# A change to a kernel

A Trainium2 kernel in raw Bass. Each change is traced through the code before it is run; then its result is given, and at the end why.

## The inputs

The reference program's inputs, by name, type and shape:

~~~text
L0_attn_x: float32 [4, 1024, 256]
L0_attn_Wq: float32 [256, 256]
L0_attn_bq: float32 [256]
L0_attn_Wk: float32 [256, 64]
L0_attn_bk: float32 [64]
L0_attn_Wv: float32 [256, 64]
L0_attn_bv: float32 [64]
L0_attn_Wc: float32 [64, 64]
L0_attn_We: float32 [64, 64]
L0_attn_Wo: float32 [256, 256]
L0_attn_bo: float32 [256]
L0_attn_gamma: float32 [256]
L0_attn_beta: float32 [256]
L0_ffn_W_r: float32 [256, 256]
L0_ffn_W_k: float32 [256, 256]
L0_ffn_W_v: float32 [256, 256]
L0_ffn_mu_r: float32 [256]
L0_ffn_mu_k: float32 [256]
~~~

## The kernel

This version passes the check below. Parts that the changes do not touch are left out, as marked.

~~~python
from contextlib import ExitStack
import numpy as np
import concourse.bass as bass
from concourse import mybir
P = 128
ALU = mybir.AluOpType
ACT = mybir.ActivationFunctionType
F32 = mybir.dt.float32
F32R = mybir.dt.float32r
AX_X = mybir.AxisListType.X
LN_EPS = 1e-5
DEN_EPS = 1e-6
def build(nc, x, wq, bq, wk, bk, wv, bv, wc, we, wo, bo, gamma, beta, w_r, w_k, w_v, mu_r, mu_k, out):
    NB, S, D = x.shape
    NC = S // P
    KD = D // P
    G, HD = 4, 16
    KV = G * HD
    HALF = P // 2
    T = NB * P
    XBUF, SLOTS = 3, 6
# ... lines 22 to 24 left out
    with ExitStack() as ctx:
        def sb(name, *shape):
            return ctx.enter_context(nc.sbuf_tensor(name, [P, *shape], F32))
        def pair(name, *shape):
            return [sb(f"{name}{i}", *shape) for i in range(2)]
        def sem(name):
            return ctx.enter_context(nc.semaphore(name))
        def bank(name, *shape):
            return ctx.enter_context(nc.psum_tensor(name, [P, *shape], F32))
        def flat(t):
            names = "abcd"[:len(t.shape) - 1]
            return t[:] if len(names) == 1 else t[:].rearrange(f"p {' '.join(names)} -> p ({' '.join(names)})")
        def view(t, start, *shape):
            part = flat(t)[:, start:start + int(np.prod(shape))]
# ... lines 39 to 42 left out
        x0, x1, x2 = bank("ps_x0", 512), bank("ps_x1", 512), bank("ps_x2", 512)
        z0, z1, z2, z3 = (ps_z[:, g, :] for g in range(G))
# ... lines 45 to 50 left out
        neg_one, neg_half, ln_eps = sb("neg_one", NB), sb("neg_half", NB), sb("ln_eps", NB)
        wait_carrier = sb("wait_carrier", 1)
        wc_in, we_in, bkv_col = sb("wc_in", 64), sb("we_in", 64), sb("bkv_col", 2)
        wcT, cewe = sb("wcT", 64), sb("cewe", KV)
        wkv_sb, bkv_bc = sb("wkv_sb", KD, 2 * KV), sb("bkv_bc", 2 * KV)
        bq_col, neg_bq, bq_1 = sb("bq_col", 2), sb("neg_bq", 2), sb("bq_1", 2)
        gamma_bc, beta_bc, bo_bc = sb("gamma_bc", D), sb("beta_bc", D), sb("bo_bc", D)
        mu_r_col, mu_k_col = sb("mu_r_col", KD), sb("mu_k_col", KD)
        wq_sb, wo_sb = sb("wq_sb", KD, 2, P), sb("wo_sb", 2, D)
        wrT, wkT, wvT = sb("wrT", KD, D), sb("wkT", KD, D), sb("wvT", KD, D)
# ... lines 61 to 66 stand in the diff
        kb, ek, kf = sb("kb", NB, KV), sb("ek", NB, KV), sb("kf", NB, G, 2, HD)
# ... lines 68 to 74 stand in the diff
        probs = pair("probs", G, 2 * P)
        oT = pair("oT", 2, NB, P)
        ka_p, wv_p = ([ctx.enter_context(nc.sbuf_tensor(f"{name}_{part}", [P, *shape], F32R)) for part in ("high", "low")]
                      for name, shape in (("ka", (2, T)), ("wv", (KD, D))))
        s_kd = sem("kf_doubled")
# ... lines 80 to 86 stand in the diff
        stats1, mv1, rstd1 = sb("stats1", NB, 6), sb("mv1", NB, 2), sb("rstd1", NB)
        neg_mean1, nbias1 = sb("neg_mean1", NB), sb("nbias1", NB)
        s_nb1, s_n1 = sem("nbias1_ready"), sem("y_scaled")
# ... lines 90 to 96 stand in the diff
        wk_in, wv_in = view(k_act, 2 * D + 2 * P, KD, KV), view(k_act, 2 * D + 2 * P + KD * KV, KD, KV)
        c_in, bias_in = sem("compression_weights_in"), sem("kv_biases_in")
        kv_in, q_in, ffn_w_in, rows_in = sem("kv_weights_in"), sem("q_weights_in"), sem("ffn_weights_in"), sem("rows_in")
        wq_ready, out_stored, x_loaded = sem("wq_ready"), [sem(f"out_stored{i}") for i in range(2)], [sem(f"x_loaded{i}") for i in range(XBUF)]
        pool_link, pool_const, dve_const, bias_lhs = sem("pool_link"), sem("pool_const"), sem("dve_const"), sem("bias_lhs")
        prep_ps, prep_sb, ffn_w_ps, ffn_w_sb = sem("prep_ps"), sem("prep_sb"), sem("ffn_weights_ps"), sem("ffn_weights_ready")
        s_st0, s_rs0, s_nb0, s_a, s_xb, s_ab = (
# ... lines 104 to 111 stand in the diff
            sem("prod_ready"), sem("den_ps"), sem("rden_ready"), sem("rdenbc_ps"), sem("rdenbc_ready"))
        s_sc, s_pr, s_o, s_oT = sem("scores_ps"), sem("probs_ready"), sem("o_ps"), sem("oT_ready")
        s_y_ps, s_y, s_st1, s_rs1, s_t, s_x2 = (
            sem("y_ps"), sem("y_ready"), sem("stats1_done"), sem("rstd1_done"), sem("t_ready"), sem("x2_ready"))
        s_st2, s_rs2, s_nb2, s_z = sem("stats2_done"), sem("rstd2_done"), sem("nbias2_ready"), sem("z_ready")
        s_zT_ps, s_zcar, s_zT, s_dz, s_xk, s_xr = (
            sem("zT_ps"), sem("zshift_ready"), sem("zT_ready"), sem("dz_ready"), sem("xk_ready"), sem("xr_ready"))
        s_vl, s_gl = sem("last_v_ps"), sem("last_gated")
        s_var = sem("first_variance_ready")
        s_last, s_lastp, s_den = sem("last_out_ready"), sem("last_out_ready_pool"), sem("den_ready")
        s_k_ps, s_rl, s_ka, s_r_ps, s_th, s_v_ps, s_gt, s_out = (
            sem("k_ps"), sem("relu_ready"), sem("kact_ready"), sem("r_ps"), sem("tanh_ready"), sem("v_ps"),
            sem("gated_ready"), sem("out_ready"))
        LAST = NC - 1
# ... lines 126 to 136 left out
                      for g in range(G)]
        row_loads += [(dst[:], v.rearrange("(k p) -> p k", p=P)) for v, dst in ((mu_r, mu_r_col), (mu_k, mu_k_col))]
# ... lines 139 to 144 stand in the diff
            def load(n):
                if n >= XBUF:
                    sp.wait_ge(s_xb, n - XBUF + 1)
                    sp.wait_ge(s_a, 4 * (n - XBUF) + 4)
                sp.dma_start(x_in[n % XBUF][:], chunk_at(x, n)).then_inc(x_loaded[n % XBUF], 16)
            def store(m):
                for i in range(2):
                    if m < LAST:
                        sp.wait_ge(s_out, 2 * m + i + 1)
                    else:
# ... lines 155 to 161 stand in the diff
                    sp.dma_start(dst, src).then_inc(kv_in, 16)
                for dst, src in bias_loads:
                    sp.dma_start(dst, src).then_inc(bias_in, 16)
                load(1)
                for dst, src in ffn_loads:
                    sp.dma_start(dst, src).then_inc(ffn_w_in, 16)
                for dst, src in row_loads:
                    sp.dma_start(dst, src).then_inc(rows_in, 16)
# ... lines 170 to 179 left out
        def _(pool):
            PL = nc.gpsimd
            links = [0]
            def link(ins):
                links[0] += 1
                ins.then_inc(pool_link, 1)
                pool.wait_ge(pool_link, links[0])
            def rstd(dst, mv, done, value):
                PL.tensor_tensor(dst[:], mv[:, :, 1], ln_eps[:], ALU.add).then_inc(done, 1)
                pool.wait_ge(done, value)
                PL.tensor_tensor(dst[:], dst[:], neg_half[:], ALU.pow).then_inc(done, 1)
            def scale_and_bias(n, mv, neg_mean, dst, nbias, stats_done, done, bias_done):
                pool.wait_ge(stats_done, 8 * n + 8)
                PL.tensor_tensor(neg_mean[:], mv[:, :, 0], neg_one[:], ALU.mult).then_inc(bias_done, 1)
# ... lines 194 to 196 left out
                PL.tensor_tensor(nbias[:], neg_mean[:], dst[:], ALU.mult).then_inc(bias_done, 1)
            def norm_x(n):
# ... lines 199 to 204 stand in the diff
                    pool.wait_ge(s_x2, 4 * m)
                rstd(rstd1, mv1, s_rs1, 2 * m + 1)
            def scale_residual(m):
                for b in range(NB + 1):
                    if b < NB:
                        pool.wait_ge(s_n1, b + 1)
                        PL.tensor_tensor(y_tok[:, b, :], y_tok[:, b, :], gamma_bc[:], ALU.mult).then_inc(s_t, 1)
# ... lines 212 to 219 left out
            def add_bo(n):
# ... lines 221 to 223 left out
                PL.tensor_tensor(abo_tok[n % 2][:], a_tok[n % 2][:], bo_bc[:].unsqueeze(1).to_broadcast([P, NB, D]),
                                 ALU.add).then_inc(s_ab, 1)
            def add_beta(n):
                if n >= 2:
                    pool.wait_ge(s_x2, 4 * n - 4)
                pool.wait_ge(x_loaded[n % XBUF], x_value(n))
                PL.tensor_tensor(xb_tok[n % 2][:], x_in[n % XBUF][:], beta_bc[:].unsqueeze(1).to_broadcast([P, NB, D]),
                                 ALU.add).then_inc(s_xb, 1)
            def denominator_terms(n):
                pool.wait_ge(s_ks, 4 * n + 4)
# ... lines 234 to 241 stand in the diff
                    if m >= 1:
                        pool.wait_ge(s_xr, 2 * m - 1 + k)
                    PL.tensor_tensor(dz[:, k], zT[:, k, :, 1:P + 1], zT[:, k, :, 0:P], ALU.subtract).then_inc(s_dz, 1)
# ... lines 245 to 264 stand in the diff
                    if m >= 0:
                        scale_and_bias(m, mv1, neg_mean1, rstd1, nbias1, s_st1, s_rs1, s_nb1)
                        scale_residual(m)
                    else:
                        pool.wait_ge(s_kf, 2 * n + 2)
                    if m < 0:
                        add_bo(n)
                        add_beta(n)
                        pool.wait_ge(wr_split, 1)
                        PL.tensor_tensor(wr_p[1][:], wrT[:], wr_p[0][:].bitcast(F32), ALU.subtract).then_inc(wr_split, 1)
# ... lines 275 to 284 left out
            def finale(c):
# ... lines 286 to 291 left out
                for h in range(2):
                    rows = slice(2 * h, 2 * h + 2)
                    pool.wait_ge(s_st2, 8 * c + 4 * h + 4)
                    if h == 0:
                        pool.wait_ge(s_z, 4 * c)
                    PL.tensor_tensor(neg_mean2[:, rows], mv2[:, rows, 0], neg_one[:, rows], ALU.mult).then_inc(s_nb2, 1)
                    PL.tensor_tensor(rstd2[:, rows], mv2[:, rows, 1], ln_eps[:, rows], ALU.add).then_inc(s_rs2, 1)
                    pool.wait_ge(s_rs2, 2 * c + 2 * h + 1)
                    PL.tensor_tensor(rstd2[:, rows], rstd2[:, rows], neg_half[:, rows], ALU.pow).then_inc(s_rs2, 1)
                    pool.wait_ge(s_rs2, 2 * c + 2 * h + 2)
                    pool.wait_ge(s_nb2, 2 * c + 2 * h + 1)
                    PL.tensor_tensor(nbias2[:, rows], neg_mean2[:, rows], rstd2[:, rows], ALU.mult).then_inc(s_nb2, 1)
                finish(f)
# ... lines 305 to 312 stand in the diff
                                  pattern=[[-1, P]], channel_multiplier=1))
            link(PL.memset(head_cols[:], 1.0))
            link(PL.affine_select(out=head_cols[:], in_=head_cols[:], compare_op=ALU.is_ge, fill=0.0, base=0,
                                  pattern=[[P, 2], [-HD, 32]], channel_multiplier=1))
            link(PL.affine_select(out=head_cols[:], in_=head_cols[:], compare_op=ALU.is_ge, fill=0.0, base=HD - 1,
# ... lines 318 to 323 stand in the diff
                rows = slice(2 * h, 2 * h + 2)
                pool.wait_ge(s_var, h + 1)
                PL.tensor_tensor(rstd0[:, rows], rstd0[:, rows], neg_half[:, rows], ALU.pow).then_inc(s_rs0, 1)
            PL.tensor_tensor(neg_mean0[:], mv0[:, :, 0], neg_one[:], ALU.mult).then_inc(s_nb0, 1)
            pool.wait_ge(s_rs0, 2)
            pool.wait_ge(s_nb0, 1)
            PL.tensor_tensor(nbias0[:], neg_mean0[:], rstd0[:], ALU.mult).then_inc(s_nb0, 1)
            norm_x(1)
            link(PL.memset(causal[:], 1.0))
# ... lines 333 to 337 left out
            for b in range(NB):
                rows = head_rows[32 * b:32 * b + 32, :, :].rearrange("p a (n d) -> p a n d", d=HD)
# ... lines 340 to 357 left out
        def _(pe):
# ... lines 359 to 374 left out
            def queries(n, a, bk_):
                for k in range(KD):
                    last = mm(bk_[:, :], wq_sb[:, k, a, :], aT[:, k, :], start=(k == 0), stop=(k == KD - 1))
                last.then_inc(s_q_ps, 1)
# ... lines 379 to 387 left out
            def keys_transposed(n):
# ... lines 389 to 391 left out
                for b in range(NB):
                    last = tr(x2[:, b * P:(b + 1) * P], kf[:, b, :, :, :], ident[:])
                last.then_inc(s_kT_ps, 1)
            def state_increments(n):
                pe.wait_ge(s_vh, n + 1)
                if n:
                    pe.wait_ge(s_qf, 2 * n + 1)
                for b in range(NB):
                    for g in range(G):
                        last = mm(x0[32 * g:32 * g + 32, 32 * b:32 * b + 32], kf[:, b, g, :, :],
# ... lines 402 to 409 stand in the diff
                last.then_inc(s_den_ps, 1)
            def spread_reciprocals(n, banks):
                pe.wait_ge(s_rden, n + 1)
                for a in range(2):
                    for b in range(NB):
                        rows = slice(32 * b, 32 * b + 32)
                        last = mm(banks[b][:, a * P:(a + 1) * P], head_rows[rows, a, :], rden[rows, :],
                                  start=True, stop=True, skip_group_check=True)
                last.then_inc(s_rb_ps, 1)
            def scores(c, b):
# ... lines 420 to 428 left out
                for u in range(2):
                    for g in range(G):
                        rows, t0 = slice(32 * g, 32 * g + 32), b * P + HALF * u
# ... lines 432 to 435 left out
            def outputs(c, b):
# ... lines 437 to 442 left out
                for u in range(2):
                    slot, t0 = (2 * c + u) % SLOTS, b * P + HALF * u
                    for g in range(G):
                        rows = slice(32 * g, 32 * g + 32)
# ... lines 447 to 473 left out
            def mix_r(m, i, bk_):
                pe.wait_ge(s_xr, 2 * m + 2)
                for b in (2 * i, 2 * i + 1):
                    for k in range(KD):
# ... lines 478 to 492 stand in the diff
            def mix_v(m, i, bk_):
                pe.wait_ge(s_ka, 2 * m + 2)
                for b in (2 * i, 2 * i + 1):
                    for k in range(KD):
                        last = mm(bk_[:, (b % 2) * D:(b % 2 + 1) * D], k_act[:, k, b * P:(b + 1) * P], wvT[:, k, :],
# ... lines 498 to 567 left out
            def first_full_step(c, n, m):
# ... lines 569 to 572 left out
                transpose_z(0, x0, x2)
                pe.wait_ge(s_pr, 8 * c + 2)
                spread_reciprocals(c, (z0, z1, z2, z3))
                pe.wait_ge(s_y, 2 * m + 1)
                out_projection(m, 1, x1)
                scores(c, 1)
                pe.wait_ge(s_zT, 2)
                keys_values(n)
# ... lines 581 to 589 stand in the diff
                pe.wait_ge(wq_split, 2)
                query_parts(n, 0, x0)
                if f >= 0:
                    pe.wait_ge(s_th, 2 * f + 1)
                elif m >= 0:
# ... lines 595 to 597 left out
                query_parts(n, 1, x1)
# ... lines 599 to 635 left out
            def finale(c):
# ... lines 637 to 675 left out
                transpose_z(c, x0, x2)
                pe.wait_ge(s_gt, 2 * f + 1)
                mix_v_parts(m, 0, x1)
# ... lines 679 to 681 left out
                mix_k(c, 0, z0)
                pe.wait_ge(s_rl, 2 * m + 2)
# ... lines 684 to 692 stand in the diff
            pe.wait_ge(pool_link, 2)
            keep_busy(10)
# ... lines 695 to 698 left out
            for i, w in enumerate((wk_in, wv_in)):
                for k in range(KD):
                    last = tr(z1[0:64, i * D + k * P:i * D + (k + 1) * P], w[:, k, :], ident[:])
# ... lines 702 to 741 left out
        def _(act):
            AC = nc.scalar
            def copy(dst, src, **kw):
                return AC.activation(dst, src, ACT.Copy, **kw)
            def a_out(n, k):
                if n >= 1:
                    act.wait_ge(s_q_ps, 2 * n)
                act.wait_ge(s_aT_ps, 2 * n + k + 1)
                copy(aT[:, k, :], (x2, x0)[k][:, :]).then_inc(s_aT, 1)
            def keys(n):
# ... lines 752 to 764 stand in the diff
            def values(n):
                act.wait_ge(s_kv, 2 * n + 2)
                if n >= 2:
                    act.wait_ge(s_o, 4 * n - 4)
                for j in range(2):
                    for u in range(2):
                        copy(v_pad[n % 2][HALF * j:HALF * j + HALF, :, u, :, j, :],
                             v_half[HALF * u:HALF * u + HALF, :, 1, :].rearrange("p b (g d) -> p b g d", d=HD)
                             ).then_inc(s_vp, 1)
# ... lines 774 to 779 stand in the diff
                    for j in range(2):
                        copy(state[:, (2 * n + 1 + u) % SLOTS, :, j, :], tail[n % 2][:, :, u, :],
                             scale=row_mask[:, j:j + 1]).then_inc(s_state, 1)
            def keys_transposed(n):
# ... lines 784 to 786 left out
                for j in range(2):
                    copy(kfT[n % 2][:, :, j, :], x2[:, :].rearrange("p (r s) -> p r s", s=HALF),
                         scale=row_mask[:, j:j + 1]).then_inc(s_kT, 1)
            def reciprocals(n):
                act.wait_ge(s_rb_ps, n + 1)
# ... lines 792 to 797 stand in the diff
                if n >= 2:
                    act.wait_ge(s_aT_ps, 2 * n - 2)
                    act.wait_ge(s_ab, n - 1)
                for b in rows:
                    AC.activation(a_tok[n % 2][:, b, :], x_in[n % XBUF][:, b, :], ACT.Identity, bias=nbias0[:, b:b + 1],
                                  scale=rstd0[:, b:b + 1]).then_inc(s_a, 1)
            def normalise_y(m):
                act.wait_ge(s_nb1, 2 * m + 2)
                for b in range(NB):
                    AC.activation(y_tok[:, b, :], y_tok[:, b, :], ACT.Identity, bias=nbias1[:, b:b + 1],
                                  scale=rstd1[:, b:b + 1]).then_inc(s_n1, 1)
            def normalise_z(m):
# ... lines 810 to 812 left out
                for b in range(NB):
                    if m == LAST and b == 2:
                        act.wait_ge(s_nb2, 2 * m + 4)
                    AC.activation(z_tok[:, b, :], x2_tok[m % 3][:, b, :], ACT.Identity, bias=nbias2[:, b:b + 1],
                                  scale=rstd2[:, b:b + 1]).then_inc(s_z, 1)
            def shift_z(m, bk0, bk1):
# ... lines 819 to 822 left out
                for k, bk_ in ((0, bk0), (1, bk1)):
                    act.wait_ge(s_zT_ps, 2 * m + k + 1)
                    copy(zT[:, k, :, 1:P + 1], bk_[:, :].rearrange("p (b t) -> p b t", b=NB)).then_inc(s_zT, 1)
            def channel_k(m, n, bk_, parts=False):
# ... lines 827 to 829 left out
                AC.activation(k_act[:, n, :], bk_[:, :], ACT.Relu).then_inc(s_rl, 1)
                act.wait_ge(s_rl, 2 * m + n + 1)
                AC.activation(k_act[:, n, :], k_act[:, n, :], ACT.Square).then_inc(s_ka, 1)
# ... lines 833 to 838 stand in the diff
                    act.wait_ge(s_out, 2 * m - 1 + i)
                AC.activation(tanh_r[:, i, :], bk_[:, :], ACT.Tanh, scale=0.5).then_inc(s_th, 1)
            def step(c):
                n, m, f = c + 1, c - 1, c - 2
                if f >= 1:
                    shift_z(f, x0, x1)
# ... lines 845 to 848 left out
                if f == 0:
                    normalise_z(0)
                    shift_z(0, x0, x2)
                if c == 0:
                    act.wait_ge(ffn_w_ps, 1)
# ... lines 854 to 872 stand in the diff
                if c == 0:
                    act.wait_ge(ffn_w_sb, 1)
# ... lines 875 to 883 stand in the diff
                    keys_transposed(n)
                state_blocks(n)
# ... lines 886 to 891 stand in the diff
                    act.wait_ge(ffn_w_ps, 3)
                    copy(flat(wvT), x1[:, :], scale=0.5).then_inc(ffn_w_sb, 1)
                    act.wait_ge(ffn_w_sb, 3)
                    copy(flat(wv_p[0]), flat(wvT)).then_inc(wv_split, 1)
                if m >= 1:
                    normalise_z(m)
            def finale(c):
# ... lines 899 to 904 left out
                shift_z(m, x0, x2)
                gate_r(f, 0, z2)
                gate_r(f, 1, z3)
                channel_k(m, 0, z0, True)
                channel_k(m, 1, z1, True)
                normalise_z(c)
# ... lines 911 to 919 stand in the diff
                gate_r(c, 1, z3)
            with nc.allow_non_contiguous_dma(reason="bias and mixing vectors, one element a partition"):
# ... lines 922 to 926 left out
            copy(wcT[0:64, :], z0[0:64, 0:64])
            copy(wkvT[0:64, :, :].rearrange("p i n -> p (i n)"), z1[0:64, :]).then_inc(prep_sb, 1)
# ... lines 929 to 950 left out
            for j in range(2):
                copy(kfT[0][:, :, j, :], x2[:, :].rearrange("p (r s) -> p r s", s=HALF),
                     scale=row_mask[:, j:j + 1]).then_inc(s_kT, 1)
# ... lines 954 to 960 left out
        def _(dve):
            V = nc.vector
# ... lines 963 to 976 left out
            def keys_values(n, parts=(0, 1)):
                dve.wait_ge(s_kv_ps, n + 1)
                if n >= 1:
                    dve.wait_ge(s_vp, 4 * n)
                    dve.wait_ge(s_dS_ps, n)
                kv = x0[:, :].rearrange("p (b n) -> p b n", b=NB)
                bias = bkv_bc[:].unsqueeze(1).to_broadcast([P, NB, 2 * KV])
                if 0 in parts:
                    V.tensor_tensor(kb[:], kv[:, :, 0:KV], bias[:, :, 0:KV], ALU.add).then_inc(s_kv, 1)
                if 1 in parts:
# ... lines 987 to 994 stand in the diff
                                           op0=ALU.add, op1=ALU.max).then_inc(s_kf, 2 if n else 1)
            def queries(n, a, bk_):
                dve.wait_ge(s_eq, 2 * n + a + 1)
                V.scalar_tensor_tensor(out=qf[n % 2][:, a, :], in0=bk_[:, :], scalar=bq_1[:, a:a + 1],
                                       in1=eq[:, a, :], op0=ALU.add, op1=ALU.max).then_inc(s_qf, 1)
# ... lines 1000 to 1006 stand in the diff
                                         ALU.mult, ALU.add).then_inc(s_ks, 1)
            def states(n):
                dve.wait_ge(s_dS_ps, n + 1)
# ... lines 1010 to 1026 stand in the diff
                dve.wait_ge(s_sc, 8 * c + 2 * b + 2)
                V.tensor_tensor(probs[b % 2][:].rearrange("p g (r s) -> p g r s", s=HALF),
                                ps_z[:, :, 0:2 * P].rearrange("p g (r s) -> p g r s", s=HALF),
                                causal[:].unsqueeze(1).unsqueeze(1).to_broadcast([P, G, 4, HALF]),
                                ALU.mult).then_inc(s_pr, 2)
# ... lines 1032 to 1041 left out
            def add_residual(m, i, bk_):
                if i == 0:
                    dve.wait_ge(s_ab, m + 1)
                    if m >= 1:
                        dve.wait_ge(s_x2, 4 * m)
                        dve.wait_ge(s_rs1, 2 * m)
                dve.wait_ge(s_y_ps, 2 * m + i + 1)
                V.tensor_tensor(y_tok[:, 2 * i:2 * i + 2, :], bk_[:, :].rearrange("p (b d) -> p b d", b=2),
                                abo_tok[m % 2][:, 2 * i:2 * i + 2, :], ALU.add).then_inc(s_y, 1)
                dve.wait_ge(s_y, 2 * m + i + 1)
                row_stats(y_tok, stats1, s_st1, 8 * m, (2 * i, 2 * i + 1))
                if i == 1:
                    row_means(stats1, mv1, s_st1, 8 * m)
            def centre(m):
                dve.wait_ge(s_st1, 8 * m + 8)
                for b in range(NB):
                    V.scalar_tensor_tensor(out=y_tok[:, b, :], in0=y_tok[:, b, :], scalar=mv1[:, b, 0:1], in1=gamma_bc[:],
                                           op0=ALU.subtract, op1=ALU.mult).then_inc(s_t, 1)
            def second_residual(m, rows=range(NB)):
# ... lines 1061 to 1068 stand in the diff
                                           in1=xb_tok[m % 2][:, b, :], op0=ALU.mult, op1=ALU.add).then_inc(s_x2, 1)
            def second_stats(m, rows=range(NB)):
                if m >= 1:
                    dve.wait_ge(s_nb2, 2 * m)
                dve.wait_ge(s_x2, 4 * m + rows[-1] + 1)
                row_stats(x2_tok[m % 3], stats2, s_st2, 8 * m, rows)
                if rows[-1] == NB - 1:
# ... lines 1076 to 1086 left out
            def gate(m, i, bk_):
                dve.wait_ge(s_th, 2 * m + i + 1)
                dve.wait_ge(s_v_ps, 2 * m + i + 1)
                V.scalar_tensor_tensor(out=tanh_r[:, i, :], in0=tanh_r[:, i, :], scalar=1.0, in1=bk_[:, :],
                                       op0=ALU.add, op1=ALU.mult).then_inc(s_gt, 1)
            def step(c):
                n, m, f = c + 1, c - 1, c - 2
                if c == 0 or c >= 3:
# ... lines 1095 to 1114 stand in the diff
                key_features(n)
                low_a(n)
                second_residual(m)
                divide(c, 0)
# ... lines 1119 to 1126 stand in the diff
                second_stats(m)
                mask(c, 3)
                divide(c, 2)
# ... lines 1130 to 1133 left out
                gate(f, 0, x1)
                gate(f, 1, x2)
            def low_a(n):
# ... lines 1137 to 1142 stand in the diff
                    dve.wait_ge(s_v_ps, 2 * m)
                V.tensor_tensor(ka_p[1][:, n, :], k_act[:, n, :], ka_p[0][:, n, :].bitcast(F32), ALU.subtract).then_inc(s_kal, 1)
            def short_step(c, n, m):
                if m >= 0:
                    low_a(n)
                    add_residual(m, 0, x1)
                    add_residual(m, 1, x2)
# ... lines 1150 to 1173 left out
            def finale(c):
# ... lines 1175 to 1199 left out
                for h in range(2):
                    rows = (2 * h, 2 * h + 1)
# ... lines 1202 to 1205 left out
                    row_stats(x2_tok[c % 3], stats2, s_st2, 8 * c, rows)
                    row_means(stats2, mv2, s_st2, 8 * c + 4 * h, rows)
                low_part(m, 0)
                low_part(m, 1)
                gate(f, 0, x1)
                gate(f, 1, ps_y)
                for k in range(KD):
                    token_difference(c, k)
# ... lines 1214 to 1223 stand in the diff
                low_part(c, 1)
                for b in range(NB):
                    i, cols = b // 2, slice((b % 2) * D, (b % 2 + 1) * D)
                    dve.wait_ge(s_th, 2 * c + i + 1)
                    dve.wait_ge(s_vl, b + 1)
# ... lines 1229 to 1237 stand in the diff
            V.memset(ones[:], 1.0).then_inc(dve_const, 1)
            dve.wait_ge(x_loaded[0], x_value(0))
            for h in range(2):
                rows = slice(2 * h, 2 * h + 2)
                row_stats(x_in[0], stats0, s_st0, 0, (2 * h, 2 * h + 1))
                dve.wait_ge(s_st0, 4 * h + 2)
                V.memset(wait_carrier[:], 0.0)
                for b in (2 * h, 2 * h + 1):
                    V.bn_aggr(mv0[:, b, :], stats0[:, b, :]).then_inc(s_st0, 1)
# ... lines 1247 to 1298 left out
~~~

## The check

Each version is built for the chip and then run in the instruction-level simulator with its race detector on. The run must end, and the outputs must be finite and agree with the reference within bounds. A version can fail by a data race, a semaphore race, a deadlock, NaN or inf, wrong values, a read of memory that it has not written, or a refusal by the build. The simulator fills memory that was never written with NaN and refuses most reads of bytes that still belong to an earlier tile.

## Change 1, to the kernel above

~~~diff
--- before.py
+++ after.py
@@ -61,6 +61,9 @@
         x_in = [sb(f"x_in{i}", NB, D) for i in range(XBUF)]
         a_tok, abo_tok, xb_tok = pair("a_tok", NB, D), pair("abo_tok", NB, D), pair("xb_tok", NB, D)
         x2_tok = [sb(f"x2_tok{i}", NB, D) for i in range(3)]
+        sum0, sq0, mean16 = sb("sum0", NB), sb("sq0", NB), sb("mean16", NB)
+        neg_share, neg_share16 = sb("neg_share", NB), sb("neg_share16", NB)
+        s_xs, s_xq = sem("x_sums"), sem("x_squares")
         stats0, mv0, rstd0, neg_mean0, nbias0 = sb("stats0", NB, 6), sb("mv0", NB, 2), sb("rstd0", NB), sb("neg_mean0", NB), sb("nbias0", NB)
         aT = sb("aT", KD, T)
         eq, qf = sb("eq", 2, T), pair("qf", 2, T)
@@ -68,7 +71,7 @@
         v_half, v_pad = sb("v_half", NB, 2, KV), pair("v_pad", NB, 2, G, 2, HD)
         kfT = pair("kfT", 2 * NB, 2, HALF)
         ksum = pair("ksum", NB, P)
-        prod = sb("prod", 2, T)
+        prod = eq
         rden, rden_bc = sb("rden", P), pair("rden_bc", NB, 2, P)
         tail = pair("tail", NB, 2, HD)
         state = sb("state", SLOTS, NB, 2, HD)
@@ -80,7 +83,8 @@
         aT_p, wq_p = ([ctx.enter_context(nc.sbuf_tensor(f"{name}_{part}", [P, *shape], F32R)) for part in ("high", "low")]
                       for name, shape in (("aT", (KD, T)), ("wq", (KD, 2, P))))
         wr_p = [ctx.enter_context(nc.sbuf_tensor(f"wr_{part}", [P, KD, D], F32R)) for part in ("high", "low")]
-        xr_p, wr_split, s_xrh, s_xrl = aT_p, sem("wr_split"), sem("xr_high"), sem("xr_low")
+        xr_p = [ctx.enter_context(nc.sbuf_tensor(f"xr_{part}", [P, KD, T], F32R)) for part in ("high", "low")]
+        wr_split, s_xrh, s_xrl = sem("wr_split"), sem("xr_high"), sem("xr_low")
         s_aTh, s_aTl, wq_split = sem("aT_high"), sem("aT_low"), sem("wq_split")
         s_kah, s_kal, wv_split = sem("kact_high"), sem("kact_low"), sem("wv_split")
         y_tok, z_tok = sb("y_tok", NB, D), sb("z_tok", NB, D)
@@ -90,7 +94,7 @@
         stats2, mv2, rstd2, neg_mean2, nbias2 = sb("stats2", NB, 6), sb("mv2", NB, 2), sb("rstd2", NB), sb("neg_mean2", NB), sb("nbias2", NB)
         zT, dz = sb("zT", KD, NB, P + 1), sb("dz", KD, NB, P)
         xk, xr = sb("xk", KD, NB, P), sb("xr", KD, NB, P)
-        k_act, tanh_r, out_tok = sb("k_act", 2, T), sb("tanh_r", 2, 512), sb("out_tok", NB, D)
+        k_act, tanh_r = sb("k_act", 2, T), sb("tanh_r", 2, 512)
         ffn_in = [view(xk, 0, KD, D), view(xk, KD * D, KD, D), view(xr, 0, KD, D)]
         wq_in = view(xr, KD * D, KD, D)
         wkvT, bkv_lhs = view(k_act, 0, 2, D), view(k_act, 2 * D, 2, P)
@@ -104,8 +108,8 @@
             sem("stats0_done"), sem("rstd0_done"), sem("nbias0_ready"), sem("a_ready"), sem("xbeta_ready"), sem("abo_ready"))
         s_aT_ps, s_aT, s_q_ps, s_nq, s_eq, s_qf = (
             sem("aT_ps"), sem("aT_ready"), sem("q_ps"), sem("negq"), sem("expq"), sem("qf_ready"))
-        s_kv_ps, s_kv, s_ek, s_ekm, s_kf, s_vh, s_vp = (
-            sem("kv_ps"), sem("kv_ready"), sem("expk"), sem("expk_min"), sem("kf_ready"), sem("v_half_ready"), sem("v_heads_ready"))
+        s_kv_ps, s_kv, s_ek, s_nk, s_kf, s_vh, s_vp = (
+            sem("kv_ps"), sem("kv_ready"), sem("expk"), sem("negk"), sem("kf_ready"), sem("v_half_ready"), sem("v_heads_ready"))
         s_kT_ps, s_kT, s_ks, s_dS_ps, s_tail, s_state = (
             sem("kT_ps"), sem("kT_ready"), sem("ksum_ready"), sem("dstate_ps"), sem("tail_ready"), sem("state_ready"))
         s_prod, s_den_ps, s_rden, s_rb_ps, s_rb = (
@@ -139,6 +143,7 @@
         KV_IN, C_IN, BIAS_IN, Q_IN, FFN_IN, ROWS_IN = (
             16 * len(part) for part in (kv_loads, c_loads, bias_loads, q_loads, ffn_loads, row_loads))
         ka_value = lambda m: 2 * m + 2 if m < LAST - 1 else 2 * m
+        xr_value = lambda m: 2 * m + 2 if m < LAST else 2 * (LAST - 2) + 2
         x_value = lambda n: 16 * (n // XBUF) + 16
         @block.sync
         def _(sp):
@@ -155,7 +160,7 @@
                         sp.wait_ge(s_last, i + 1)
                         sp.wait_ge(s_lastp, i + 1)
                     sp.dma_start(chunk_at(out, m)[:, 2 * i:2 * i + 2, :],
-                                 out_tok[:, 2 * i:2 * i + 2, :]).then_inc(out_stored[i], 16)
+                                 x2_tok[m % 3][:, 2 * i:2 * i + 2, :]).then_inc(out_stored[i], 16)
             load(0)
             with nc.allow_non_contiguous_dma(reason="bias and mixing vectors, one element a partition"):
                 for dst, src in kv_loads:
@@ -199,6 +204,19 @@
                 if n >= 1:
                     pool.wait_ge(s_a, 4 * n)
                 scale_and_bias(n, mv0, neg_mean0, rstd0, nbias0, s_st0, s_rs0, s_nb0)
+            def mean_x(n):
+                pool.wait_ge(s_a, 4 * n)
+                pool.wait_ge(s_xs, 4 * (n - 3))
+                PL.tensor_tensor(neg_mean0[:], sum0[:], neg_share[:], ALU.mult)
+                PL.tensor_tensor(mean16[:], sum0[:], neg_share16[:], ALU.mult).then_inc(s_nb0, 1)
+            def scale_x(n):
+                pool.wait_ge(s_xq, 4 * (n - 3))
+                PL.tensor_tensor(rstd0[:], sq0[:], ln_eps[:], ALU.add).then_inc(s_rs0, 1)
+                pool.wait_ge(s_rs0, 2 * n + 1)
+                PL.tensor_tensor(rstd0[:], rstd0[:], neg_half[:], ALU.pow).then_inc(s_rs0, 1)
+                pool.wait_ge(s_rs0, 2 * n + 2)
+                pool.wait_ge(s_nb0, 2 * n + 1)
+                PL.tensor_tensor(nbias0[:], neg_mean0[:], rstd0[:], ALU.mult).then_inc(s_nb0, 1)
             def first_norm(m):
                 pool.wait_ge(s_st1, 8 * m + 8)
                 if m >= 1:
@@ -234,8 +252,8 @@
                 pool.wait_ge(s_qf, 2 * n + 2)
                 if n >= 1:
                     pool.wait_ge(s_den_ps, n)
-                PL.tensor_tensor(prod[:], qf[n % 2][:], flat(ksum[n % 2]).unsqueeze(1).to_broadcast([P, 2, T]),
-                                 ALU.mult).then_inc(s_prod, 1)
+                for a in range(2):
+                    PL.tensor_tensor(prod[:, a, :], qf[n % 2][:, a, :], flat(ksum[n % 2]), ALU.mult).then_inc(s_prod, 1)
             def token_difference(m):
                 for k in range(KD):
                     pool.wait_ge(s_zT, 2 * m + k + 1)
@@ -245,20 +263,22 @@
             def finish(m):
                 for i in range(2):
                     pool.wait_ge(s_gt, 2 * m + i + 1)
-                    if m >= 1:
-                        pool.wait_ge(out_stored[i], 16 * m)
-                    PL.tensor_tensor(out_tok[:, 2 * i:2 * i + 2, :], tanh_r[:, i].rearrange("p (b d) -> p b d", b=2),
+                    PL.tensor_tensor(x2_tok[m % 3][:, 2 * i:2 * i + 2, :], tanh_r[:, i].rearrange("p (b d) -> p b d", b=2),
                                      x2_tok[m % 3][:, 2 * i:2 * i + 2, :], ALU.add).then_inc(s_out, 1)
             def step(c):
                 n, m, f = c + 1, c - 1, c - 2
                 if f >= 0:
                     token_difference(f)
-                if n + 1 < NC:
+                if f < 0:
                     norm_x(n + 1)
                 if f >= 0:
                     add_bo(n)
                     first_norm(m)
+                    if n + 1 < NC:
+                        mean_x(n + 1)
                     add_beta(n)
+                    if n + 1 < NC:
+                        scale_x(n + 1)
                     denominator_terms(n)
                     second_norm(m)
                 else:
@@ -305,8 +325,7 @@
                 finish(m)
                 for i in range(2):
                     pool.wait_ge(s_gl, 2 * i + 1)
-                    pool.wait_ge(out_stored[i], 16 * c)
-                    PL.tensor_tensor(out_tok[:, 2 * i, :], tanh_r[:, i, 0:D], x2_tok[c % 3][:, 2 * i, :],
+                    PL.tensor_tensor(x2_tok[c % 3][:, 2 * i, :], tanh_r[:, i, 0:D], x2_tok[c % 3][:, 2 * i, :],
                                      ALU.add).then_inc(s_lastp, 1)
             link(PL.memset(ident[:], 0.0))
             link(PL.affine_select(out=ident[:], in_=ident[:], compare_op=ALU.not_equal, fill=1.0, base=0,
@@ -318,6 +337,8 @@
                                   pattern=[[-P, 2], [HD, 32]], channel_multiplier=-1))
             link(PL.memset(ln_eps[:], LN_EPS))
             link(PL.memset(neg_one[:], -1.0))
+            link(PL.memset(neg_share[:], -1.0 / D))
+            link(PL.memset(neg_share16[:], -1.0 / (16 * D)))
             PL.memset(neg_half[:], -0.5).then_inc(pool_const, 1)
             pool.wait_ge(pool_const, 1)
             for h in range(2):
@@ -402,8 +423,8 @@
                                   v_half[:, b, :, HD * g:HD * g + HD], start=True, stop=True, skip_group_check=True)
                 last.then_inc(s_dS_ps, 1)
             def denominators(n):
-                pe.wait_ge(s_prod, n + 1)
                 for a in range(2):
+                    pe.wait_ge(s_prod, 2 * n + a + 1)
                     for b in range(NB):
                         last = mm(x0[32 * b:32 * b + 32, 0:P], head_cols[:, a, :], prod[:, a, b * P:(b + 1) * P],
                                   start=(a == 0), stop=(a == 1), skip_group_check=True)
@@ -478,15 +499,15 @@
                         last = mm(bk_[:, (b % 2) * D:(b % 2 + 1) * D], xr[:, k, b, :], wrT[:, k, :],
                                   start=(k == 0), stop=(k == KD - 1))
                 last.then_inc(s_r_ps, 1)
-            def mix_r_parts(i, bk_):
-                pe.wait_ge(s_xrh, 2)
+            def mix_r_parts(m, i, bk_):
+                pe.wait_ge(s_xrh, xr_value(m))
                 for b in (2 * i, 2 * i + 1):
                     out = bk_[:, (b % 2) * D:(b % 2 + 1) * D]
                     for k in range(KD):
                         for part in range(2):
                             mm(out, xr_p[0][:, k, b * P:(b + 1) * P], wr_p[part][:, k, :], start=(k == 0 and part == 0), stop=False)
                     if b == 0:
-                        pe.wait_ge(s_xrl, 2)
+                        pe.wait_ge(s_xrl, xr_value(m))
                     for k in range(KD):
                         last = mm(out, xr_p[1][:, k, b * P:(b + 1) * P], wr_p[0][:, k, :], start=False, stop=(k == KD - 1))
                 last.then_inc(s_r_ps, 1)
@@ -581,9 +602,10 @@
             def middle_of_step(c, n, m, f):
                 if f >= 0:
                     pe.wait_ge(s_y, 2 * m + (1 if f else 2))
-                    mix_r(f, 0, x1)
+                    pe.wait_ge(wr_split, 2)
+                    mix_r_parts(f, 0, x1)
                     pe.wait_ge(s_y, 2 * m + 2)
-                    mix_r(f, 1, x2)
+                    mix_r_parts(f, 1, x2)
                 outputs(c, 0)
                 scores(c, 2)
                 pe.wait_ge(s_kv, 2 * n + 2)
@@ -684,9 +706,9 @@
                 mix_k(c, 1, z1)
                 pe.wait_ge(s_th, 2 * m + 1)
                 pe.wait_ge(wr_split, 2)
-                mix_r_parts(0, z2)
+                mix_r_parts(c, 0, z2)
                 pe.wait_ge(s_th, 2 * m + 2)
-                mix_r_parts(1, z3)
+                mix_r_parts(c, 1, z3)
                 pe.wait_ge(s_gt, 2 * m + 1)
                 pe.wait_ge(s_gt, 2 * m + 2)
                 mix_v_by_batch(c, (x1, ps_y, x0, x2))
@@ -752,13 +774,16 @@
                 act.wait_ge(s_kv, 2 * n + 1)
                 if n >= 1:
                     act.wait_ge(s_kf, 2 * n)
-                AC.activation(ek[:], kb[:], ACT.Exp).then_inc(s_ek, 1)
+                AC.activation(ek[:], kb[:], ACT.Relu, scale=-1.0).then_inc(s_nk, 1)
+                act.wait_ge(s_nk, n + 1)
+                AC.activation(ek[:], ek[:], ACT.Exp, scale=-1.0).then_inc(s_ek, 1)
                 act.wait_ge(s_kv, 2 * n + 2)
                 copy(v_half[0:HALF, :, 0, :], v_half[0:HALF, :, 1, :]).then_inc(s_vh, 1)
             def queries(n, a, bk_):
                 act.wait_ge(s_q_ps, 2 * n + a + 1)
                 if n >= 1:
                     act.wait_ge(s_qf, 2 * n - 1 + a)
+                    act.wait_ge(s_den_ps, n)
                 AC.activation(eq[:, a, :], bk_[:, :], ACT.Relu, bias=neg_bq[:, a:a + 1], scale=-1.0).then_inc(s_nq, 1)
                 act.wait_ge(s_nq, 2 * n + a + 1)
                 AC.activation(eq[:, a, :], eq[:, a, :], ACT.Exp, scale=-1.0).then_inc(s_eq, 1)
@@ -774,6 +799,10 @@
             def double_keys(n):
                 act.wait_ge(s_kf, 2 * n + 2)
                 copy(kf[:, :, :, 1, :], kf[:, :, :, 0, :]).then_inc(s_kd, 1)
+            def guarded_denominators(n):
+                act.wait_ge(s_den_ps, n + 1)
+                act.wait_ge(s_rb_ps, n)
+                copy(rden[:], x0[:, 0:P], bias=DEN_EPS).then_inc(s_den, 1)
             def state_blocks(n):
                 act.wait_ge(s_tail, n + 1)
                 for u in range(2):
@@ -792,6 +821,18 @@
                 if n >= 2:
                     act.wait_ge(s_oT, 4 * n - 4)
                 copy(rden_bc[n % 2][:].rearrange("p b a t -> p b (a t)"), ps_z[:, :, 0:2 * P]).then_inc(s_rb, 1)
+            def sums_x(n):
+                act.wait_ge(x_loaded[n % XBUF], x_value(n))
+                act.wait_ge(s_aT_ps, 2 * n - 2)
+                act.wait_ge(s_ab, n - 1)
+                act.wait_ge(s_nb0, 2 * n)
+                for b in range(NB):
+                    copy(a_tok[n % 2][:, b, :], x_in[n % XBUF][:, b, :], accum_out=sum0[:, b:b + 1]).then_inc(s_xs, 1)
+            def squares_x(n, rows):
+                act.wait_ge(s_nb0, 2 * n + 1)
+                for b in rows:
+                    AC.activation(a_tok[n % 2][:, b, :], x_in[n % XBUF][:, b, :], ACT.Square, bias=mean16[:, b:b + 1],
+                                  scale=1.0 / 16, accum_out=sq0[:, b:b + 1]).then_inc(s_xq, 1)
             def normalise_x(n, rows=range(NB)):
                 act.wait_ge(x_loaded[n % XBUF], x_value(n))
                 act.wait_ge(s_nb0, 2 * n + 2)
@@ -833,6 +874,12 @@
                 if parts:
                     act.wait_ge(s_ka, 2 * m + n + 1)
                     copy(ka_p[0][:, n, :], k_act[:, n, :]).then_inc(s_kah, 1)
+            def high_xr(m):
+                if m >= 1:
+                    act.wait_ge(s_r_ps, 2 * m)
+                for k in range(KD):
+                    act.wait_ge(s_xr, 2 * m + k + 1)
+                    copy(xr_p[0][:, k, :], xr[:, k].rearrange("p b t -> p (b t)")).then_inc(s_xrh, 1)
             def gate_r(m, i, bk_):
                 act.wait_ge(s_r_ps, 2 * m + i + 1)
                 if m >= 1:
@@ -854,19 +901,28 @@
                     copy(flat(wrT), x1[:, :]).then_inc(ffn_w_sb, 1)
                 if c in (0, 2):
                     reciprocals(c)
+                if f >= 0:
+                    high_xr(f)
                 for k in range(KD):
                     act.wait_ge(s_aT, 2 * n + k + 1)
                     copy(aT_p[0][:, k, :], aT[:, k, :]).then_inc(s_aTh, 1)
                 if c == 1:
                     reciprocals(c)
+                on_act = 2 <= c and n + 1 < NC
                 if c == 0:
                     keys(n)
-                if n + 1 < NC:
+                if c >= 3:
+                    values(c)
+                if on_act:
+                    sums_x(n + 1)
+                elif n + 1 < NC:
                     normalise_x(n + 1)
                 if c >= 1:
                     keys(n)
                 if f >= 0:
                     gate_r(f, 0, x1)
+                if on_act:
+                    squares_x(n + 1, (0, 1))
                 if c == 1:
                     normalise_y(m)
                 double_keys(n)
@@ -875,9 +931,14 @@
                     copy(flat(wr_p[0]), flat(wrT)).then_inc(wr_split, 1)
                 if f >= 0:
                     gate_r(f, 1, x2)
+                if on_act:
+                    squares_x(n + 1, (2, 3))
                 queries(n, 0, x0)
                 queries(n, 1, x1)
-                values(n)
+                if on_act:
+                    normalise_x(n + 1)
+                else:
+                    values(n)
                 if c == 0:
                     act.wait_ge(ffn_w_ps, 2)
                     copy(flat(wkT), x1[:, :]).then_inc(ffn_w_sb, 1)
@@ -886,6 +947,8 @@
                 if f >= 0:
                     channel_k(f, 0, x1, True)
                     channel_k(f, 1, x0, True)
+                if f >= 0:
+                    guarded_denominators(n)
                 if c >= 1:
                     keys_transposed(n)
                 if c == 0:
@@ -911,9 +974,7 @@
                 shift_z(c, x0, x2)
                 gate_r(m, 0, z2)
                 gate_r(m, 1, z3)
-                for k in range(KD):
-                    act.wait_ge(s_xr, 2 * c + k + 1)
-                    copy(xr_p[0][:, k, :], xr[:, k].rearrange("p b t -> p (b t)")).then_inc(s_xrh, 1)
+                high_xr(c)
                 channel_k(c, 0, z0, True)
                 channel_k(c, 1, z1, True)
                 gate_r(c, 0, z2)
@@ -987,8 +1048,6 @@
                     V.tensor_tensor(v_half[:, :, 1, :], kv[:, :, KV:2 * KV], bias[:, :, KV:2 * KV], ALU.add).then_inc(s_kv, 1)
             def key_features(n):
                 dve.wait_ge(s_ek, n + 1)
-                V.tensor_scalar(ek[:], ek[:], 1.0, None, ALU.min).then_inc(s_ekm, 1)
-                dve.wait_ge(s_ekm, n + 1)
                 for j in range(1 if n else 2):
                     V.scalar_tensor_tensor(out=kf[:, :, :, j, :], in0=kb[:].rearrange("p b (g d) -> p b g d", d=HD),
                                            scalar=1.0, in1=ek[:].rearrange("p b (g d) -> p b g d", d=HD),
@@ -1000,7 +1059,7 @@
             def key_sums(n):
                 dve.wait_ge(s_kT_ps, n + 1)
                 if n >= 2:
-                    dve.wait_ge(s_prod, n - 1)
+                    dve.wait_ge(s_prod, 2 * n - 2)
                 for b in range(NB):
                     before = ksum[(n - 1) % 2][:, b, P - 1:P] if n else 0.0
                     V.tensor_tensor_scan(ksum[n % 2][:, b, :], ones[:], x2[:, b * P:(b + 1) * P], before,
@@ -1010,17 +1069,18 @@
                 V.tensor_tensor(tail[n % 2][:], x0[:, 0:NB * 2 * HD].rearrange("p (b u d) -> p b u d", b=NB, u=2),
                                 tail[(n - 1) % 2][:, :, 1:2, :].to_broadcast([P, NB, 2, HD]), ALU.add).then_inc(s_tail, 1)
             def reciprocal(n):
-                dve.wait_ge(s_den_ps, n + 1)
-                if n >= 1:
-                    dve.wait_ge(s_rb_ps, n)
-                V.tensor_scalar(rden[:], x0[:, 0:P], DEN_EPS, None, ALU.add).then_inc(s_den, 1)
+                if n < 3:
+                    dve.wait_ge(s_den_ps, n + 1)
+                    if n >= 1:
+                        dve.wait_ge(s_rb_ps, n)
+                    V.tensor_scalar(rden[:], x0[:, 0:P], DEN_EPS, None, ALU.add).then_inc(s_den, 1)
                 dve.wait_ge(s_den, n + 1)
                 V.reciprocal(rden[:], rden[:]).then_inc(s_rden, 1)
             def prepare_denominators():
                 dve.wait_ge(s_ks, 4)
                 dve.wait_ge(s_qf, 2)
                 V.tensor_tensor(prod[:], qf[0][:], flat(ksum[0]).unsqueeze(1).to_broadcast([P, 2, T]),
-                                ALU.mult).then_inc(s_prod, 1)
+                                ALU.mult).then_inc(s_prod, 2)
             def mask(c, b):
                 if c or b >= 2:
                     dve.wait_ge(s_o, 4 * c + b - 1)
@@ -1061,8 +1121,8 @@
                 dve.wait_ge(s_rs1, 2 * m + 2)
                 dve.wait_ge(s_xb, m + 1)
                 if m >= 3:
-                    dve.wait_ge(s_out, 2 * m - 4)
-                    dve.wait_ge(s_z, 4 * m - 8)
+                    dve.wait_ge(out_stored[0], 16 * (m - 2))
+                    dve.wait_ge(out_stored[1], 16 * (m - 2))
                 for b in rows:
                     dve.wait_ge(s_t, 4 * m + b + 1)
                     V.scalar_tensor_tensor(out=x2_tok[m % 3][:, b, :], in0=y_tok[:, b, :], scalar=rstd1[:, b:b + 1],
@@ -1095,20 +1155,18 @@
                     mask(c, 0)
                 if c == 0:
                     reciprocal(0)
-                if n + 1 < NC:
+                if f < 0:
                     norm_x(n + 1)
-                if f < 0:
                     short_step(c, n, m)
                     return
                 if f == 0:
                     add_residual(m, 0, x1)
                 token_shift(f, 0, *for_r)
                 token_shift(f, 1, *for_r)
-                if f == 0:
-                    add_residual(m, 1, x1)
                 if f >= 1:
                     add_residual(m, 0, x1)
-                    add_residual(m, 1, x2)
+                low_xr(f)
+                add_residual(m, 1, x2 if f else x1)
                 mask(c, 1)
                 keys_values(n)
                 centre(m)
@@ -1119,8 +1177,8 @@
                 mask(c, 2)
                 queries(n, 0, x0)
                 token_shift(f, 0, *for_k)
+                queries(n, 1, x1)
                 token_shift(f, 1, *for_k)
-                queries(n, 1, x1)
                 divide(c, 1)
                 states(n)
                 key_sums(n)
@@ -1137,6 +1195,13 @@
                 for k in range(KD):
                     dve.wait_ge(s_aTh, 2 * n - 1 + k)
                     V.tensor_tensor(aT_p[1][:, k, :], aT[:, k, :], aT_p[0][:, k, :].bitcast(F32), ALU.subtract).then_inc(s_aTl, 1)
+            def low_xr(m):
+                if m >= 1:
+                    dve.wait_ge(s_r_ps, 2 * m)
+                for k in range(KD):
+                    dve.wait_ge(s_xrh, xr_value(m) - 1 + k)
+                    V.tensor_tensor(xr_p[1][:, k, :], xr[:, k].rearrange("p b t -> p (b t)"), xr_p[0][:, k, :].bitcast(F32),
+                                    ALU.subtract).then_inc(s_xrl, 1)
             def low_part(m, n):
                 dve.wait_ge(s_kah, ka_value(m) - 1 + n)
                 if m >= 1:
@@ -1214,10 +1279,7 @@
                     token_shift(c, k, *for_k)
                 token_shift(c, 0, *for_r)
                 token_shift(c, 1, *for_r)
-                for k in range(KD):
-                    dve.wait_ge(s_xrh, k + 1)
-                    V.tensor_tensor(xr_p[1][:, k, :], xr[:, k].rearrange("p b t -> p (b t)"), xr_p[0][:, k, :].bitcast(F32),
-                                    ALU.subtract).then_inc(s_xrl, 1)
+                low_xr(c)
                 gate(m, 0, x1)
                 gate(m, 1, ps_y)
                 low_part(c, 0)
@@ -1229,9 +1291,8 @@
                     V.scalar_tensor_tensor(out=tanh_r[:, i, cols], in0=tanh_r[:, i, cols], scalar=1.0,
                                            in1=(x1, ps_y, x0, x2)[b][:, 0:D], op0=ALU.add, op1=ALU.mult).then_inc(s_gl, 1)
                     if b % 2:
-                        dve.wait_ge(out_stored[i], 16 * c)
                         dve.wait_ge(s_gl, b + 1)
-                        V.tensor_tensor(out_tok[:, b, :], tanh_r[:, i, cols], x2_tok[c % 3][:, b, :], ALU.add).then_inc(s_last, 1)
+                        V.tensor_tensor(x2_tok[c % 3][:, b, :], tanh_r[:, i, cols], x2_tok[c % 3][:, b, :], ALU.add).then_inc(s_last, 1)
             for t in (*v_pad, v_half, tail[1]):
                 V.memset(t[:], 0.0)
             V.memset(state[:, 0, :, :, :], 0.0).then_inc(s_state, 1)
~~~

### Trace

1. The diff in order.
 - New [P,4] buffers sum0, sq0, mean16, neg_share, neg_share16; semaphores s_xs, s_xq.
 - prod becomes eq; xr_p gets its own F32R buffers; out_tok goes, and results land in x2_tok[m % 3].
 - s_ekm becomes s_nk; xr_value is added; store reads x2_tok.
 - Pool: mean_x, scale_x, per-half s_prod, finish in place without its out_stored wait, new step order, two memsets.
 - PE: s_prod 2n+a+1; mix_r_parts takes m and serves the middle steps.
 - ACT: keys by Relu then Exp, the s_den_ps wait in queries, guarded_denominators, sums_x, squares_x, high_xr, values postponed.
 - DVE: min removed, key_sums wait, reciprocal split at n = 3, second_residual waits out_stored, low_xr, reordered step, last output in place.

2. Space and names. `view(b=NB)` over a 512-column bank gives NB = 4, T = 512; two 128-column halves give D = 256, KD = 2. xr_p adds 2×2×512×4 = 8192 bytes; prod (4096) and out_tok (4096) leave. The growth is five 16-byte rows. eq is created before `prod = eq`, with the same shape [2, T].

3. Statistics on ACT. Is the variance right? mean16 = -sum/(16·256); Square of x/16 + mean16 summed over 256 gives sum (x-mean)²/256, the variance. neg_mean0 and nbias0 follow with the right signs. The first user is c = 2: sums_x(4) raises s_xs to 4, and mean_x(4) waits 4·(4-3) = 4. s_nb0 gains two per chunk, s_rs0 two per chunk, as in norm_x. sums_x(n) waits s_nb0 >= 2n, so sum0 of the previous chunk has been read; squares_x follows mean_x(n), which follows normalise_x(n-1) through s_a >= 4n. The three writes of a_tok are chained through Pool's s_nb0. neg_mean0 lacks its own increment, but the later mean16 increment on the same queue covers it; each Pool core also serves its own partitions. This closes.

4. Can the new waits form a ring? In step c, ACT runs sums_x, keys, gate_r 0, squares 0-1, gate_r 1, squares 2-3, queries, normalise_x. Pool runs first_norm, mean_x, add_beta, scale_x, denominator_terms. mean_x needs sums_x, which needs s_nb0 = 2(n+1) from the previous step; gate_r needs PE's mix_r_parts, which needs s_y from DVE. DVE's low_xr(f) needs high_xr(f), earlier on ACT than sums_x. No printed edge returns. The PE positions of the a transposes and of denominators are left out.

5. xr_value. The middle steps convert f = 0 to LAST-3, the finale converts c = LAST. Before the finale s_xrh is 2(LAST-2); xr_value(LAST) = 2(LAST-2)+2, matching. high_xr(m) and low_xr(m) wait s_r_ps >= 2m, so PE has finished with the earlier parts. xr itself is rewritten after mix_r_parts, which already waited for both parts. wr_split reaches 2 from ACT and Pool. Closed.

6. prod as eq. Pool writes it after s_qf >= 2n+2, the DVE reads of eq; PE reads it; ACT's queries(n) waits s_den_ps >= n, chunk n-1's denominators. prepare_denominators raises s_prod by 2, so denominators(0) sees 1 and 2. key_sums(n) waits 2n-2, the two halves of chunks 0 to n-2. No gap here.

7. keys, values, denominators. exp(-relu(-k)) equals min(exp(k), 1). The on_act steps c = 2 to LAST-2 postpone values(n); the next step's `values(c)` with c >= 3 takes each exactly once, and LAST-1 does both. keys_values(n) waits s_vp >= 4n, and values(c) stands before keys(n) on ACT. guarded_denominators serves n >= 3 and reciprocal adds epsilon only for n < 3, so s_den gains one per chunk. The Copy has an immediate bias; the Trainium skill states that ACTIVATE takes bias as an immediate.

8. Output in place. Does finish(m) overwrite x2_tok under a reader? s_gt comes after tanh, the r matmul, the token shift and z, so normalise_z and the statistics have read it. The next writer is second_residual(m) in slot m % 3, which must follow store(m-3): `dve.wait_ge(out_stored[0], 16 * (m - 2))`. For m = 3 that is 16, store(0); for m = 4 it is 32, stores 0 and 1. The count is right if only those stores can have contributed.

9. Can another store contribute to out_stored[0] during that wait? Store(m) now waits only s_out >= 2m+i+1 (or s_last and s_lastp). The removed lines were `if m >= 1: pool.wait_ge(out_stored[i], 16 * m)` in finish: store(m-1) had to land before finish(m) could raise s_out. That kept one store in flight on each semaphore. With them gone, finish(1) runs in Pool step 3 after s_gt, and store(1) is then issued. second_residual(3) belongs to DVE step 4. Nothing printed makes store(1) wait for store(0).

10. An indirect order? finish(m-2) depends on gate(m-2), in DVE step m, which follows second_residual(m-1), which waits only for store(m-4). So for some m store(m-3) and store(m-2) may both be in flight when second_residual(m) waits 16(m-2). The load waits, s_xb and s_a, do not concern stores. Part of SP's loop is left out, but the removed Pool wait was the visible guard.

11. Does sharing the queue order them? The Trainium skill says completion is not FIFO per issuing engine, and that with two DMAs in flight on one semaphore the wait can pass before the earlier has fully landed, since the later one's engine completions fill the count. Where both are in flight, some +1 increments of store(m-2) can stand in for missing ones of store(m-3). Then x2_tok[m % 3] would be rewritten while store(m-3) still reads it. The neighbours keep the discipline: load(n) on x_loaded[n % 3] waits s_xb of chunk n-3, which itself waited for that load. out_stored no longer has it.

12. Forecast. Arithmetic, counts and slot reuse close elsewhere. The wait on out_stored in second_residual can be met by increments of two unordered stores, so a semaphore race is expected, with the overwrite of x2_tok as its consequence. The remaining doubt is SP's unseen loop.

Verdict before the run: it fails with a semaphore race (chance of passing: 30 in 100).

### Result

The version failed with a semaphore race.

~~~text
SemaphoreRace: DVE (I-4507) waits for semaphore $121 out_stored0 >= 48, which can be met by SP (I-95) (incremented it to 48) and also by SP (I-99) (incremented it to 64): on hardware the wait may pass after either.
~~~

## Trying a fix

Steps 9 to 11 found it. DVE's 48 is `16 * (m - 2)` at m = 5; SP's increments to 48 and 64 are store(2) and store(3), half 0. A wait in `store` orders both halves and the finale's stores, leaving Pool and DVE unheld.

~~~diff
--- before.py
+++ after.py
@@ -160,4 +160,6 @@
                         sp.wait_ge(s_last, i + 1)
                         sp.wait_ge(s_lastp, i + 1)
+                    if m >= 1:
+                        sp.wait_ge(out_stored[i], 16 * m)
                     sp.dma_start(chunk_at(out, m)[:, 2 * i:2 * i + 2, :],
                                  x2_tok[m % 3][:, 2 * i:2 * i + 2, :]).then_inc(out_stored[i], 16)
~~~

Each store now starts only after its predecessor on the same semaphore has reached 16 * m, so the increment to 64 follows the 48 that DVE counts. The new wait depends only on DMAs already issued, so it closes no ring, though it can hold later loads on SP. Counts and space stay unchanged. The remaining risk is another fault that the race hid, perhaps in left-out lines. Chance of passing: 80 in 100.

The patched version passed the check.

The pass confirms that ordering the stores on each `out_stored` semaphore removes the reported race; the patched version was not run on a chip. It is a cure, since store(3) cannot be issued until the count is 48. It gives up two stores in flight on one semaphore and can hold later loads on SP. The finale's last store did not need the new wait for this race: its results depend on the last `second_residual`, so its increments come after every wait there on `out_stored`.

## Why change 1 failed

The rule comes from the message and from settled behaviour: an increment that a wait did not count is safe when it is ordered after the wait or after the increments that were counted, and a DMA's increment that is neither can stand in for a counted one. The Trainium skill's DMA page agrees, as each engine posts its own +1. Before the change, Pool's wait in `finish` held back the result that store(m) needs until store(m-1) had landed. By that page a chip is exposed too: the DVE could overwrite slot 2 while store(2) still reads it (not run).

The trace in hindsight. The forecast was right. Steps 9 to 11 decide it. Step 8 worked m = 3 and m = 4 (waits 16 and 32), while the message names the wait for 48; the formula is the same, and why that trip is the one named is not shown. Step 9's place for `finish(1)`, step 5's "xr itself is rewritten after mix_r_parts" and step 4's ring check rest partly on left-out lines. The first result settles step 12's doubt about SP's unseen loop: nothing there ordered the two stores. The patched version's pass shows no further fault behind this one.

To carry over. When a change removes a wait on a DMA's completion semaphore, check whether that wait also kept the next DMA on the same semaphore from being issued, and whether any remaining wait for an intermediate count now has two DMAs that can fill it.
